# Four-layer decoder with cross-attention, self-attention, gated convolution and expert feed-forwards

A Trainium2 kernel in raw Bass, and a series of changes to it. Each change is traced through the code, then its result is given.

The kernel keeps the residual of 1024 tokens by 256 features in SBUF as `core.x` and runs twelve blocks over it, each made of several `Stage`s. Inside a stage an `nc.Block()` gives each engine its own program: DMA queues load weights and context, TensorE multiplies and transposes into PSUM banks, ScalarE takes exponentials and copies, and VectorE handles biases, masks, maxima and sums. The attention stages loop with `Fori` over batches or token tiles. Semaphores whose waits count up from zero order producers and consumers within a stage. When a stage ends, its semaphores are cleared and freed, all engines meet at a barrier, and its SBUF and PSUM tensors are released for the next stage.

## The inputs

The reference program's inputs, by name, type and shape:

~~~text
x: float32 [16, 64, 256]
ctx_1024: float32 [16, 1601, 256]
mask_Bx1xS2_ik0: int32 [16, 1, 1601]
mask_Bx1x1xS2_ik0: int32 [16, 1, 1, 1601]
L0_xattn_ln_g: float32 [256]
L0_xattn_ln_b: float32 [256]
L0_xattn_cln_g: float32 [256]
L0_xattn_cln_b: float32 [256]
L0_xattn_Wq: float32 [256, 1024]
L0_xattn_Wkv: float32 [256, 128]
L0_xattn_Wo: float32 [1024, 256]
L0_xattn_Wff1: float32 [256, 2048]
L0_xattn_Wff2: float32 [1024, 256]
L0_attn_w_qkv: float32 [256, 768]
L0_attn_w_out: float32 [256, 256]
L0_ffn_weight: float32 [256, 256]
L0_ffn_bias: float32 [256]
L1_xattn_Wq: float32 [256, 256]
L1_xattn_bq: float32 [256]
L1_xattn_Wk: float32 [256, 256]
L1_xattn_bk: float32 [256]
L1_xattn_Wv: float32 [256, 256]
L1_xattn_bv: float32 [256]
L1_xattn_Wo: float32 [256, 256]
L1_xattn_bo: float32 [256]
L1_attn_w_att_val: float32 [16, 16, 16]
L1_attn_wv_w: float32 [256, 256]
L1_attn_wv_b: float32 [256]
L1_attn_out_w: float32 [256, 256]
L1_attn_out_b: float32 [256]
L1_ffn_shared_up: float32 [1, 256, 1024]
L1_ffn_shared_down: float32 [1, 1024, 256]
L1_ffn_routed_up: float32 [8, 256, 1024]
L1_ffn_routed_down: float32 [8, 1024, 256]
L1_ffn_router_w: float32 [256, 8]
L2_xattn_Wq: float32 [256, 256]
L2_xattn_bq: float32 [256]
L2_xattn_Wk: float32 [256, 256]
L2_xattn_bk: float32 [256]
L2_xattn_Wv: float32 [256, 256]
L2_xattn_bv: float32 [256]
L2_xattn_Wp: float32 [256, 256]
L2_xattn_bp: float32 [256]
L2_xattn_scale: float32 [1]
L2_attn_W_in: float32 [256, 768]
L2_attn_b_in: float32 [768]
L2_attn_short_w: float32 [768, 3]
L2_attn_short_b: float32 [768]
L2_attn_inner_w: float32 [256, 4]
L2_attn_inner_b: float32 [256]
L2_attn_W_out: float32 [256, 256]
L2_attn_b_out: float32 [256]
L2_ffn_norm_scale: float32 [256]
L2_ffn_w_router: float32 [8, 256]
L2_ffn_w_up: float32 [8, 1408, 256]
L2_ffn_w_down: float32 [8, 256, 704]
L3_xattn_Wq: float32 [256, 256]
L3_xattn_bq: float32 [256]
L3_xattn_Wk: float32 [256, 256]
L3_xattn_bk: float32 [256]
L3_xattn_Wv: float32 [256, 256]
L3_xattn_bv: float32 [256]
L3_xattn_Wo: float32 [256, 256]
L3_xattn_bo: float32 [256]
L3_attn_W_qkv: float32 [768, 256]
L3_attn_W_out: float32 [256, 256]
L3_ffn_Wg: float32 [256, 8]
L3_ffn_bg: float32 [8]
L3_ffn_W1: float32 [8, 256, 1024]
L3_ffn_b1: float32 [8, 1024]
L3_ffn_W2: float32 [8, 1024, 256]
L3_ffn_b2: float32 [8, 256]
~~~

## The kernel

This version passes the check below. Parts that the changes do not touch are left out, as marked.

~~~python
from contextlib import ExitStack
import numpy as np
import concourse.bass as bass
from concourse import mybir
F32 = mybir.dt.float32
I32 = mybir.dt.int32
ALU = mybir.AluOpType
ACT = mybir.ActivationFunctionType
AX = mybir.AxisListType
P = 128
B, S, D, H = 16, 64, 256, 16
T = B * S
NT = T // P
DC = D // P
DH = D // H
KEYS = 1601
KT = -(-KEYS // P)
TAIL = KEYS - (KT - 1) * P
BANK = 512
UNITS = H // 2
EPS = 1e-5
MASKED = -float(2**30)
def cols(n, step):
    return [(a, min(step, n - a)) for a in range(0, n, step)]
def keys_in(t):
    return TAIL if t == KT - 1 else P
class Core:
    def __init__(self, nc, dram, ctx):
        self.nc, self.dram = nc, dram
        self.stage = 0
        def sb(name, shape, dt=F32):
            return ctx.enter_context(nc.sbuf_tensor(name, shape, dt))
        self.x = sb("x_res", [P, NT, D])
        self.xn = sb("x_norm", [P, NT, D])
        self.xnt = sb("x_norm_t", [P, DC, T])
        self.gates = sb("gates", [P, NT, 16])
        self.ident = sb("ident", [P, P])
        self.ones = sb("ones", [P, P])
        self.head_of_pair = sb("head_of_pair", [P, 2])
class Stage:
    def __init__(self, core, name):
        core.stage += 1
        self.nc, self.ctx, self.name = core.nc, ExitStack(), f"{name}{core.stage}"
        self.sems = []
    def sb(self, name, shape, dt=F32):
        return self.ctx.enter_context(self.nc.sbuf_tensor(f"{self.name}_{name}", shape, dt))
    def banks(self, name, n, dt=F32):
        return [self.ctx.enter_context(self.nc.psum_tensor(f"{self.name}_{name}{i}", [P, BANK], dt)) for i in range(n)]
    def sem(self, name):
        self.sems.append(self.nc.alloc_semaphore(name=f"{self.name}_{name}"))
        return self.sems[-1]
    def __enter__(self):
        self.ctx.__enter__()
        return self
    def __exit__(self, *e):
        if e[0] is None:
            self.nc.clear_and_free_semaphores(self.sems)
            self.nc.all_engine_barrier()
        return self.ctx.__exit__(*e)
def load_residual(core):
    nc, d = core.nc, core.dram
    with Stage(core, "load") as s:
        loaded = s.sem("loaded")
        ones_set = s.sem("ones_set")
        with nc.Block() as block:
            @block.sync
            def _(sp):
                sp.dma_start(core.x[:, :, :], d["x"].rearrange("(t p) d -> p t d", p=P)).then_inc(loaded, 16)
                sp.dma_start(core.ident[:, :], d["c_ident"]).then_inc(loaded, 16)
                sp.dma_start(core.head_of_pair[:, :], d["c_head_of_pair"]).then_inc(loaded, 16)
                sp.wait_ge(loaded, 48)
            @block.vector
            def _(dve):
                dve.memset(core.ones[:, :], 1.0).then_inc(ones_set, 1)
                dve.wait_ge(ones_set, 1)
def store_residual(core):
    nc, d = core.nc, core.dram
    with Stage(core, "store") as s:
        stored = s.sem("stored")
        with nc.Block() as block:
            @block.sync
            def _(sp):
                sp.dma_start(d["out"].rearrange("(t p) d -> p t d", p=P), core.x[:, :, :]).then_inc(stored, 16)
                sp.wait_ge(stored, 16)
def normalise(core, src, rms=False, gamma=None, beta=None, eps=EPS):
    nc, d = core.nc, core.dram
    dst = core.xn
    with Stage(core, "norm") as s:
# ... lines 89 to 103 left out
            def _(sp):
                if gamma:
                    sp.dma_start(affine[:, 0, :], d[gamma].rearrange("(c p) -> p c", p=P),
                                 allow_slow_non_contiguous=True).then_inc(loaded, 16)
                    sp.wait_ge(loaded, 16)
                if beta:
                    sp.dma_start(affine[:, 1, :], d[beta].rearrange("(c p) -> p c", p=P),
                                 allow_slow_non_contiguous=True).then_inc(loaded, 16)
                    sp.wait_ge(loaded, 32)
# ... lines 113 to 138 left out
            def _(pe):
                for g in range(NT // 4):
                    for c in range(DC):
                        pe.wait_ge(scaled_done, 4 * g + 4)
                        for k in range(4):
                            t = 4 * g + k
                            mm = pe.transpose(turned[g * DC + c][:, k * P:(k + 1) * P],
                                              scaled[:, t, c * P:(c + 1) * P], core.ident[:, :])
                        mm.then_inc(turned_done, 1)
# ... lines 148 to 166 left out
def project_and_add(core, heads, chunks, weight, bias=None):
    nc, d = core.nc, core.dram
    with Stage(core, "proj") as s:
# ... lines 170 to 174 left out
        with nc.Block() as block:
            @block.sync
            def _(sp):
                sp.dma_start(w[:, :, :], d[weight].rearrange("(c p) f -> p c f", p=P)).then_inc(loaded, 16)
                if bias:
                    sp.dma_start(bias_rows[:, :], d[bias].partition_broadcast(P)).then_inc(loaded, 16)
                sp.wait_ge(loaded, 16 * n_loads)
            @block.tensor
            def _(pe):
                pe.wait_ge(loaded, 16 * n_loads)
                for t in range(NT):
                    if t >= 4:
                        pe.wait_ge(added, t - 3)
                    for c in range(chunks):
                        mm = pe.matmul(acc[t % 4][:, 0:D], heads[:, c, t * P:(t + 1) * P], w[:, c, :],
                                       start=(c == 0), stop=(c == chunks - 1))
                    mm.then_inc(projected, 1)
            @block.vector
            def _(dve):
                if bias:
                    dve.wait_ge(loaded, 16 * n_loads)
                    dve.tensor_tensor(core.x[:, :, :], core.x[:, :, :],
                                      bias_rows[:, :].unsqueeze(1).broadcast_to([P, NT, D]), ALU.add).then_inc(biased, 1)
                    dve.wait_ge(biased, 1)
                for t in range(NT):
                    dve.wait_ge(projected, t + 1)
                    dve.tensor_tensor(core.x[:, t, :], core.x[:, t, :], acc[t % 4][:, 0:D], ALU.add).then_inc(added, 1)
                dve.wait_ge(added, NT)
def self_attention(core, heads, wq, wk, wv, bv=None, rope=False, causal=False):
    nc, d = core.nc, core.dram
    halves = 2 if rope else 1
    with Stage(core, "self") as s:
# ... lines 207 to 237 left out
        with nc.Block() as block:
            @block.sync
            def _(sp):
                sp.dma_start(w_q[:, :, :], d[wq].rearrange("(c p) f -> p c f", p=P)).then_inc(loaded, 16)
                sp.dma_start(w_v[:, :, :], d[wv].rearrange("(c p) f -> p c f", p=P)).then_inc(loaded, 16)
                if wk:
                    sp.dma_start(w_k[:, :, :], d[wk].rearrange("(c p) f -> p c f", p=P)).then_inc(loaded, 16)
                if bv:
                    sp.dma_start(v_bias[:, :], d[bv].partition_broadcast(P)).then_inc(loaded, 16)
                if rope:
                    sp.dma_start(wave[:, :, :], d["c_wave"]).then_inc(loaded, 16)
                if causal:
                    sp.dma_start(later[:, :], d["c_later"]).then_inc(loaded, 16)
                sp.wait_ge(loaded, 16 * n_loads)
            @block.tensor
            def _(pe):
                pe.wait_ge(loaded, 16 * n_loads)
                with pe.Fori(0, NT) as i:
# ... lines 256 to 292 left out
                    for j in range(2):
                        pe.wait_ge(turn_copied, 2 * i + j + 1)
                        pe.wait_ge(v_copied, i + 1)
                        for u in range(UNITS):
                            mm = pe.matmul(mixed_ps[:, j * D + u * 32:j * D + (u + 1) * 32], probs_t[:, j, u, :],
                                           v[:, j, u * 32:(u + 1) * 32], start=True, stop=True)
                        mm.then_inc(weighed, 1)
                    for j in range(2):
                        pe.wait_ge(mixed_done, 4 * i + 2 * j + 2)
                        mm = pe.transpose(qk_ps[:, j * P:(j + 1) * P], mixed[:, j, :, :], core.ident[:, :])
                    mm.then_inc(mixed_turned, 1)
            @block.scalar
            def _(act):
                with act.Fori(0, NT) as i:
# ... lines 307 to 315 left out
                    if not bv:
                        act.activation(v[:, :, :], v_ps[0:S, :], ACT.Copy).then_inc(v_copied, 1)
                    for j in range(2):
                        act.wait_ge(shift_done, 2 * i + j + 1)
# ... lines 320 to 325 left out
            def _(dve):
# ... lines 327 to 330 left out
                with dve.Fori(0, NT) as i:
# ... lines 332 to 355 left out
                    if bv:
                        dve.wait_ge(v_projected, i + 1)
                        dve.tensor_tensor(v[:, :, :], v_ps[0:S, :].rearrange("p (j f) -> p j f", j=2),
                                          v_bias[0:S, :].unsqueeze(1).broadcast_to([S, 2, D]), ALU.add).then_inc(v_copied, 1)
                    for j in range(2):
                        dve.wait_ge(scored, 2 * i + j + 1)
                        score = score_ps[j][:, :].rearrange("p (u s) -> p u s", u=UNITS)
                        if causal:
                            dve.tensor_tensor(shifted[:, j], score,
                                              later[:, :].unsqueeze(1).broadcast_to([P, UNITS, S]), ALU.add).then_inc(masked, 1)
                            dve.wait_ge(masked, 2 * i + j + 1)
                            score = shifted[:, j]
# ... lines 368 to 376 left out
                    for j in range(2):
# ... lines 378 to 380 left out
                        for h2 in range(2):
                            rows = slice(S * h2, S * h2 + S)
                            dve.tensor_tensor(mixed[rows, j, :, :], out[rows, :, h2, :],
                                              share[rows, j, :].unsqueeze(2).broadcast_to([S, UNITS, DH]),
                                              ALU.mult).then_inc(mixed_done, 1)
                    dve.wait_ge(mixed_turned, i + 1)
                    dve.tensor_copy(heads[:, 0:2, bass.ds(i * P, P)].rearrange("p h (j s) -> p h j s", j=2),
                                    qk_ps[:, 0:2 * P].rearrange("p (j h s) -> p h j s", j=2, h=2)).then_inc(heads_out, 1)
                dve.wait_ge(heads_out, NT)
def cross_attention(core, heads, wq, wk, wv, bq=None, bk=None, bv=None, mask=None, mask_cols=None, mask_values=False,
# ... lines 391 to 399 left out
    with Stage(core, "cross") as s:
# ... lines 401 to 436 left out
        NKC = len(key_cols)
# ... lines 438 to 453 left out
        with nc.Block() as block:
            @block.sync
            def _(sp):
# ... lines 457 to 472 left out
                with sp.Fori(0, B) as b:
                    if shared:
                        sp.wait_ge(ctx_turned, n_turns * b)
                    else:
                        sp.wait_ge(v_projected, KT * b)
                    if shared:
                        rows = d["ctx"][bass.ds(b, 1), :, :].rearrange("b n f -> (b n) f")
                        sp.dma_start(ctx_raw[:, 0:KT - 1, :],
                                     rows[0:(KT - 1) * P, :].rearrange("(t p) f -> p t f", p=P)).then_inc(raw_in, 16)
                        sp.dma_start(ctx_raw[0:TAIL, KT - 1, :], rows[(KT - 1) * P:KEYS, :]).then_inc(raw_in, 16)
                    else:
                        sp.dma_start(ctx_t[:, :, :], d["ctx_t"][bass.ds(b, 1), :, :].rearrange(
                            "b (c p) n -> p (b c) n", p=P)).then_inc(raw_in, 16)
                    if mask:
                        sp.wait_ge(kept, 2 * b)
                        sp.dma_start(mask_int[:, :], d[mask][bass.ds(b, 1), :].rearrange(
                            "b n -> (b n)").partition_broadcast(P)).then_inc(mask_in, 16)
                        sp.dma_start(keep_int[:, :], d[mask_cols][bass.ds(b, 1), :, :].rearrange(
                            "b p t -> p (b t)")).then_inc(mask_in, 16)
                    if not shared:
                        sp.wait_ge(mixed_done, UNITS * b)
                        sp.wait_ge(k_copied, k_pieces * (b + 1))
                        for a in range(4):
                            sp.dma_start(k_rows[0:32, :, :].rearrange("p (c a) n -> p c a n", a=4)[:, :, a, :],
                                         k_t[32 * a:32 * a + 32, :, :]).then_inc(k_placed, 16)
                        if mask:
                            sp.wait_ge(row_ready, b + 1)
                            sp.wait_ge(rows_set, 4)
                            for u in range(UNITS):
                                sp.dma_start(k_rows[kd:kd + 1, u, :], mask_row[:, :]).then_inc(k_placed, 16)
                sp.wait_ge(raw_in, 16 * (2 if shared else 1) * B)
                if not shared:
                    sp.wait_ge(k_placed, n_placed * B)
            if mask_values:
                @block.gpsimd
                def _(pool):
                    with pool.Fori(0, B) as b:
                        pool.wait_ge(kept, 2 * (b + 1))
                        pool.wait_ge(v_copied, KT * (b + 1))
                        whole, last = v[:, 0:KT - 1, :, :], v[0:TAIL, KT - 1, :, :]
                        pool.tensor_tensor(whole[:, :, :, 0:dv], whole[:, :, :, 0:dv],
                                           keep_cols[:, 0:KT - 1].unsqueeze(2).unsqueeze(3).broadcast_to(
                                               [P, KT - 1, nk, dv]), ALU.mult).then_inc(v_masked, 1)
                        pool.tensor_tensor(last[:, :, 0:dv], last[:, :, 0:dv],
                                           keep_cols[0:TAIL, KT - 1:KT].unsqueeze(2).broadcast_to([TAIL, nk, dv]),
                                           ALU.mult).then_inc(v_masked, 1)
            @block.tensor
            def _(pe):
                pe.wait_ge(loaded, 16 * n_loads)
                pe.wait_ge(rows_set, 3)
                def scores(b, u):
                    for n, (a, w) in enumerate(key_cols):
                        if n >= 2:
                            pe.wait_ge(part_found, NKC * (UNITS * b + u) + n - 1)
                        elif u >= 1:
                            pe.wait_ge(part_found, NKC * (UNITS * b + u) + n - 1)
                        rows = kd + extra - 1
                        pe.matmul(score_ps[n % 2][:, 0:w], q_rows[0:rows, u, :, :],
                                  k_rows[0:rows, u % nk, a:a + w], start=True, stop=True).then_inc(scored, 1)
                def place_top(b, u):
                    pe.wait_ge(top_found, UNITS * b + u + 1)
                    pe.matmul(proj_ps[0][kd:kd + extra, 0:P], top_cols[:, 2 - extra:2], core.ident[:, :],
                              start=True, stop=True, tile_position=(0, kd)).then_inc(top_turned, 1)
                with pe.Fori(0, B) as b:
                    if shared:
                        pe.wait_ge(normed, KT * (b + 1))
                        n = 0
                        for c in range(DC):
                            for t0, k in key_groups:
                                if n >= 2:
                                    pe.wait_ge(ctx_placed, n_turns * b + n - 1)
                                for t in range(t0, t0 + k):
                                    m = keys_in(t)
                                    mm = pe.transpose(proj_ps[n % 2][:, (t - t0) * P:(t - t0) * P + m],
                                                      ctx_raw[0:m, t, c * P:(c + 1) * P], core.ident[0:m, 0:m])
# ... lines 548 to 554 left out
                    mm.then_inc(q_projected, 1)
                    if not shared:
                        pe.wait_ge(raw_in, 16 * (b + 1))
                    n = 0
                    for c2 in range(1 if shared else DC):
                        m = kd if shared else P
                        for a, w in key_cols:
                            if n >= 2:
                                pe.wait_ge(k_copied, k_pieces * b + n - 1)
                            for c in range(DC):
                                mm = pe.matmul(proj_ps[n % 2][0:m, 0:w], w_k[:, c, c2 * P:c2 * P + m],
                                               ctx_t[:, c, a:a + w], start=(c == 0), stop=(c == DC - 1))
                            mm.then_inc(k_projected, 1)
                            n += 1
                    nv = dv if shared else D
                    for t in range(KT):
                        if t >= 2:
                            pe.wait_ge(v_copied, KT * b + t - 1)
                        m = keys_in(t)
                        for c in range(DC):
                            mm = pe.matmul(score_ps[t % 2][0:m, 0:nv], ctx_t[:, c, t * P:t * P + m], w_v[:, c, :],
                                           start=(c == 0), stop=(c == DC - 1))
                        mm.then_inc(v_projected, 1)
                    pe.wait_ge(v_copied, KT * (b + 1))
                    if mask_values:
                        pe.wait_ge(v_masked, 2 * (b + 1))
                    pe.wait_ge(k_copied, k_pieces * (b + 1))
                    if not shared:
                        pe.wait_ge(k_placed, n_placed * (b + 1))
                    pe.wait_ge(q_split, q_cuts * (b + 1))
                    scores(b, 0)
                    place_top(b, 0)
                    for u in range(UNITS):
                        pe.wait_ge(top_placed, UNITS * b + u + 1)
                        for g, (t0, k) in enumerate(key_groups):
                            n = len(key_groups) * u + g
                            if n >= 3:
                                pe.wait_ge(exp_done, len(key_groups) * UNITS * b + n - 2)
                            for t in range(t0, t0 + k):
                                m = keys_in(t)
                                mm = pe.matmul(weight_ps[n % 3][0:m, (t - t0) * P:(t - t0 + 1) * P],
                                               k_rows[:, u % nk, t * P:t * P + m], q_rows[:, u, :, :],
                                               start=True, stop=True)
                            mm.then_inc(weighed, 1)
# ... lines 599 to 602 left out
                        for t in range(KT):
                            g = [i for i, (t0, k) in enumerate(key_groups) if t0 <= t < t0 + k][0]
                            pe.wait_ge(exp_done, len(key_groups) * (UNITS * b + u) + g + 1)
                            m = keys_in(t)
                            mm = pe.matmul(mixed_ps[:, 0:dv + 1], probs[0:m, t, :], v[0:m, t, u % nk, :],
                                           start=(t == 0), stop=(t == KT - 1))
                            if t == KT // 2 and u + 1 < UNITS:
                                place_top(b, u + 1)
                        mm.then_inc(mixed_done, 1)
                    pe.wait_ge(mixed_out, 2 * UNITS * (b + 1))
                    for c in range(out_chunks):
# ... lines 614 to 619 left out
            def _(act):
                act.wait_ge(loaded, 16 * n_loads)
                with act.Fori(0, B) as b:
# ... lines 623 to 633 left out
                    if not mask:
                        n = 0
                        for c2 in range(1 if shared else DC):
                            for a, w in key_cols:
                                act.wait_ge(k_projected, k_pieces * b + n + 1)
                                if shared:
                                    act.activation(k_rows[0:kd, 0, a:a + w], proj_ps[n % 2][0:kd, 0:w],
                                                   ACT.Copy).then_inc(k_copied, 1)
                                else:
                                    act.activation(k_t[:, c2, a:a + w], proj_ps[n % 2][:, 0:w], ACT.Identity,
                                                   bias=bias_cols[:, 1, c2:c2 + 1]).then_inc(k_copied, 1)
                                n += 1
                    if shared:
                        for t in range(KT):
                            m = keys_in(t)
                            act.wait_ge(v_projected, KT * b + t + 1)
                            act.activation(v[0:m, t, 0, 0:dv], score_ps[t % 2][0:m, 0:dv], ACT.Copy).then_inc(v_copied, 1)
                    for u in range(UNITS):
                        for g, (t0, k) in enumerate(key_groups):
# ... lines 653 to 658 left out
            def _(dve):
                dve.memset(k_rows[kd:kd + extra, :, :], 1.0).then_inc(rows_set, 1)
                dve.memset(v[:, :, :, dv:dv + 1], 1.0).then_inc(rows_set, 1)
                dve.memset(q_rows[kd:kd + extra, :, :, :], 1.0).then_inc(rows_set, 1)
                dve.memset(top_cols[:, :], 1.0).then_inc(rows_set, 1)
                dve.wait_ge(loaded, 16 * n_loads)
                dve.wait_ge(rows_set, 4)
                if scale:
                    dve.tensor_scalar(q_scale[:, :], core.head_of_pair[:, :], scale_col[:, 0:1], None,
# ... lines 668 to 672 left out
                with dve.Fori(0, B) as b:
# ... lines 674 to 694 left out
                    if mask:
                        dve.wait_ge(mask_in, 32 * (b + 1))
                        dve.wait_ge(k_placed, n_placed * b)
                        if mask_values:
                            dve.wait_ge(v_masked, 2 * b)
                        dve.tensor_scalar(keep[:, :], mask_int[:, :], 0, None, ALU.not_equal).then_inc(kept, 1)
                        dve.tensor_scalar(keep_cols[:, :], keep_int[:, :], 0, None, ALU.not_equal).then_inc(kept, 1)
                        dve.wait_ge(kept, 2 * (b + 1))
                        dve.tensor_scalar(mask_row[:, :], keep[0:1, :], -MASKED, MASKED, ALU.mult,
                                          ALU.add).then_inc(row_ready, 1)
                    dve.wait_ge(q_projected, b + 1)
                    if shared:
# ... lines 707 to 719 left out
                    if mask:
                        n = 0
                        for c2 in range(DC):
                            for a, w in key_cols:
                                dve.wait_ge(k_projected, k_pieces * b + n + 1)
                                dve.scalar_tensor_tensor(out=k_t[:, c2, a:a + w], in0=proj_ps[n % 2][:, 0:w],
                                                         scalar=bias_cols[:, 1, c2:c2 + 1], in1=keep[:, a:a + w],
                                                         op0=ALU.add, op1=ALU.mult).then_inc(k_copied, 1)
                                n += 1
                    if not shared:
                        for t in range(KT):
                            m = keys_in(t)
                            dve.wait_ge(v_projected, KT * b + t + 1)
                            dve.tensor_tensor(v[0:m, t, :, 0:dv],
                                              score_ps[t % 2][0:m, 0:D].rearrange("p (u f) -> p u f", u=UNITS),
                                              v_bias[0:m, :].rearrange("p (u f) -> p u f", u=UNITS),
                                              ALU.add).then_inc(v_copied, 1)
                    def find_top(u):
                        for n, (a, w) in enumerate(key_cols):
# ... lines 739 to 744 left out
                    def put_top(u):
                        dve.wait_ge(top_turned, UNITS * b + u + 1)
                        dve.tensor_copy(q_rows[kd:kd + extra, u, :, :], proj_ps[0][kd:kd + extra, 0:P]).then_inc(top_placed, 1)
                    find_top(0)
                    put_top(0)
                    for u in range(UNITS):
                        if u + 1 < UNITS:
                            find_top(u + 1)
                            put_top(u + 1)
                        dve.wait_ge(mixed_done, UNITS * b + u + 1)
                        dve.reciprocal(share[:, u:u + 1], mixed_ps[:, dv:dv + 1]).then_inc(share_done, 1)
                        dve.wait_ge(share_done, UNITS * b + u + 1)
                        for h2 in range(2):
# ... lines 758 to 765 left out
def choose_experts(core, router, bias=None, experts=8, first=2, by_score=False, at=0):
    nc, d = core.nc, core.dram
    E = experts
# ... lines 769 to 783 left out
        def over_tile(a):
            return a.unsqueeze(1).broadcast_to([P, NT] + list(a.shape[1:]))
        with nc.Block() as block:
            @block.sync
            def _(sp):
                sp.dma_start(w[:, :, :], d[router].rearrange("(c p) e -> p c e", p=P)).then_inc(loaded, 16)
                sp.dma_start(lower[:, :, :], d["c_lower"]).then_inc(loaded, 16)
                if bias:
                    sp.dma_start(bias_rows[:, :], d[bias].partition_broadcast(P)).then_inc(loaded, 16)
                sp.wait_ge(loaded, 16 * n_loads)
            @block.tensor
            def _(pe):
                pe.wait_ge(loaded, 16 * n_loads)
                for t in range(NT):
                    for c in range(DC):
                        mm = pe.matmul(logit[:, t * E:(t + 1) * E], core.xnt[:, c, t * P:(t + 1) * P], w[:, c, :],
                                       start=(c == 0), stop=(c == DC - 1))
                mm.then_inc(routed, 1)
            @block.scalar
            def _(act):
                act.wait_ge(step, 3)
                act.activation(prob[:, :, :], prob[:, :, :], ACT.Exp).then_inc(exp_done, 1)
# ... lines 806 to 808 left out
                def chain(i):
                    n[0] += 1
                    i.then_inc(step, 1)
                    dve.wait_ge(step, n[0])
# ... lines 813 to 837 left out
def feed_forward(core, up, down, hidden, experts, func, paired=False, up_bias=None, down_bias=None, gated=True,
# ... lines 839 to 841 left out
    NF = len(pieces)
    TH = T // BANK
# ... lines 844 to 846 left out
    with Stage(core, "ffn") as s:
# ... lines 848 to 864 left out
        with nc.Block() as block:
# ... lines 866 to 988 left out
            @block.gpsimd
            def _(pool):
                with pool.Fori(0, experts) as e:
                    pool.wait_ge(up_done, n_up * (e + 1))
                    pool.nop().then_inc(up_used, 1)
                    pool.wait_ge(out_done, n_bias + NT * (e + 1))
                    pool.nop().then_inc(down_used, 1)
def quantised_linear(core, weight, bias, grid_max=448.0, least=1e-12):
    nc, d = core.nc, core.dram
# ... lines 998 to 1017 left out
            def _(sp):
                sp.dma_start(w[:, :, :], d[weight].rearrange("(c p) f -> p c f", p=P)).then_inc(loaded, 16)
                sp.dma_start(bias_rows[:, :], d[bias].partition_broadcast(P)).then_inc(loaded, 16)
                sp.wait_ge(loaded, 32)
            @block.tensor
            def _(pe):
                pe.wait_ge(step, 2)
                for n in range(2):
                    mm = pe.transpose(turn_ps[0:1, n * P:(n + 1) * P], peak[:, n:n + 1], core.ident[:, :])
                mm.then_inc(peaks_turned, 1)
                pe.wait_ge(step, 6)
                pe.matmul(cast_ps[:, 0:2], core.ones[0:1, :], row[:, :], start=True, stop=True).then_inc(rows_cast, 1)
                pe.wait_ge(step, 19)
                for t in range(NT):
                    if t >= 4:
                        pe.wait_ge(added, t - 3)
                    for c in range(DC):
                        mm = pe.matmul(out_ps[t % 4][:, 0:D], quant[0][:, c, t * P:(t + 1) * P], quant[1][:, c, :],
                                       start=(c == 0), stop=(c == DC - 1))
                    mm.then_inc(projected, 1)
# ... lines 1038 to 1072 left out
def gated_convolution(core, mixed):
    nc, d = core.nc, core.dram
    CH = 3 * DC
    PAD = 3
    G = CH * (T // BANK)
    with Stage(core, "conv") as s:
# ... lines 1079 to 1090 left out
        with nc.Block() as block:
            @block.sync
            def _(sp):
                sp.dma_start(w_in[:, :, :], d["L2_attn_W_in"].rearrange("(c p) f -> p c f", p=P)).then_inc(loaded, 16)
                for dst, name in ((in_bias[:, :], "L2_attn_b_in"), (short_b[:, :], "L2_attn_short_b"),
                                  (inner_b[:, :], "L2_attn_inner_b")):
                    sp.dma_start(dst, d[name].rearrange("(c p) -> p c", p=P),
                                 allow_slow_non_contiguous=True).then_inc(loaded, 16)
                for dst, name in ((short_w[:, :, :], "L2_attn_short_w"), (inner_w[:, :, :], "L2_attn_inner_w")):
                    sp.dma_start(dst, d[name].rearrange("(c p) k -> p c k", p=P),
                                 allow_slow_non_contiguous=True).then_inc(loaded, 16)
                sp.wait_ge(loaded, 96)
            @block.gpsimd
            def _(pool):
                pool.memset(z[:, :, :, 0:PAD], 0.0).then_inc(padded, 1)
                pool.memset(kv[:, :, :, 0:PAD], 0.0).then_inc(padded, 1)
                pool.wait_ge(padded, 2)
            @block.tensor
            def _(pe):
                pe.wait_ge(loaded, 96)
                n = 0
                for ch in range(CH):
                    for h in range(T // BANK):
                        if n >= 4:
                            pe.wait_ge(copied, n - 3)
                        for c in range(DC):
                            mm = pe.matmul(ps[n % 4][:, :], w_in[:, c, ch * P:(ch + 1) * P],
                                           core.xnt[:, c, h * BANK:(h + 1) * BANK], start=(c == 0), stop=(c == DC - 1))
                        mm.then_inc(projected, 1)
                        n += 1
            @block.scalar
            def _(act):
                act.wait_ge(loaded, 96)
                n = 0
                for ch in range(CH):
                    for h in range(T // BANK):
                        act.wait_ge(projected, n + 1)
                        nb = BANK // S
                        act.activation(z[:, ch, h * nb:(h + 1) * nb, PAD:],
                                       ps[n % 4][:, :].rearrange("p (b s) -> p b s", s=S), ACT.Identity,
                                       bias=in_bias[:, ch:ch + 1]).then_inc(copied, 1)
                        n += 1
            @block.vector
            def _(dve):
                dve.wait_ge(loaded, 96)
                dve.wait_ge(padded, 2)
                def taps(dst, src, w, bias, done, before):
                    K = w.shape[1]
# ... lines 1139 to 1142 left out
                        else:
                            dve.wait_ge(done, before + k)
                            dve.scalar_tensor_tensor(out=dst, in0=part, scalar=w[:, k:k + 1], in1=dst, op0=ALU.mult,
                                                     op1=ALU.add).then_inc(done, 1)
                for ch in range(CH):
                    dve.wait_ge(copied, 2 * ch + 2)
                    taps(conv[:, ch], z[:, ch], short_w[:, ch, :], short_b[:, ch:ch + 1], short_done, 3 * ch)
                dve.wait_ge(short_done, 3 * CH)
                for c in range(DC):
                    dve.tensor_tensor(kv[:, c, :, PAD:], conv[:, DC + c], conv[:, 2 * DC + c], ALU.mult).then_inc(kv_done, 1)
                dve.wait_ge(kv_done, DC)
                for c in range(DC):
                    taps(conv[:, DC + c], kv[:, c], inner_w[:, c, :], inner_b[:, c:c + 1], inner_done, 4 * c)
                dve.wait_ge(inner_done, 4 * DC)
                for c in range(DC):
                    dve.tensor_tensor(mixed[:, c, :], conv[:, c].rearrange("p b s -> p (b s)"),
                                      conv[:, DC + c].rearrange("p b s -> p (b s)"), ALU.mult).then_inc(mixed_done, 1)
                dve.wait_ge(mixed_done, DC)
def build(nc, dram, stages=range(12)):
    with ExitStack() as ctx:
        core = Core(nc, dram, ctx)
        load_residual(core)
        def with_heads(chunks, attend, weight, bias=None):
            with nc.sbuf_tensor(f"heads{core.stage}", [P, chunks, T], F32) as heads:
                attend(heads)
                project_and_add(core, heads, chunks, weight, bias)
        def layer0_cross():
            normalise(core, core.x)
            normalise(core, core.xn, gamma="L0_xattn_ln_g", beta="L0_xattn_ln_b")
            with_heads(8, lambda h: cross_attention(
                core, h, "L0_xattn_Wq", "L0_xattn_Wk", "L0_xattn_Wv", context_gamma="L0_xattn_cln_g",
                context_beta="L0_xattn_cln_b"), "L0_xattn_Wo")
            feed_forward(core, "L0_xattn_Wff1", "L0_xattn_Wff2", 4 * D, 1, ACT.Silu, paired=True, gated=False)
        def cross(p, mask=None, mask_cols=None, mask_values=False, scale=None):
            normalise(core, core.x)
            with_heads(2, lambda h: cross_attention(
                core, h, p + "Wq", p + "Wk", p + "Wv", p + "bq", p + "bk", p + "bv", mask=mask, mask_cols=mask_cols,
                mask_values=mask_values, scale=scale), p + "Wo", p + "bo")
        def layer0_self():
            normalise(core, core.x)
            with_heads(2, lambda h: self_attention(core, h, "L0_attn_wq", "L0_attn_wk", "L0_attn_wv"), "L0_attn_w_out")
        def layer0_ffn():
            normalise(core, core.x)
            quantised_linear(core, "L0_ffn_weight", "L0_ffn_bias")
        def layer1_self():
            normalise(core, core.x)
            with_heads(2, lambda h: self_attention(core, h, "L1_attn_wq", None, "L1_attn_wv", bv="L1_attn_wv_b"),
                       "L1_attn_out_w", "L1_attn_out_b")
        def layer1_ffn():
            normalise(core, core.x)
            choose_experts(core, "L1_ffn_router_w", first=2, at=1)
            feed_forward(core, "L1_ffn_up", "L1_ffn_down", 1024, 9, ACT.Gelu, first_gate_one=True, add_norm=True)
        def layer2_conv():
            normalise(core, core.x)
            with_heads(2, lambda h: gated_convolution(core, h), "L2_attn_W_out", "L2_attn_b_out")
        def layer2_ffn():
            normalise(core, core.x)
            normalise(core, core.xn, rms=True, gamma="L2_ffn_norm_scale", eps=1e-6)
            choose_experts(core, "L2_ffn_w_router", first=2, by_score=True)
            feed_forward(core, "L2_ffn_w_up", "L2_ffn_w_down", 704, 8, ACT.Silu, paired=True, add_norm=True)
        def layer3_self():
            normalise(core, core.x)
            with_heads(2, lambda h: self_attention(core, h, "L3_attn_wq", "L3_attn_wk", "L3_attn_wv", rope=True,
                                                   causal=True), "L3_attn_W_out")
        def layer3_ffn():
            normalise(core, core.x)
            choose_experts(core, "L3_ffn_Wg", bias="L3_ffn_bg", first=1)
            feed_forward(core, "L3_ffn_W1", "L3_ffn_W2", 1024, 8, ACT.Silu, up_bias="L3_ffn_b1", down_bias="L3_ffn_b2")
        run = [
            layer0_cross, layer0_self, layer0_ffn,
            lambda: cross("L1_xattn_", mask="mask1", mask_cols="mask1_cols", mask_values=True), layer1_self, layer1_ffn,
            lambda: cross("L2_xattn_", scale="L2_xattn_scale"), layer2_conv, layer2_ffn,
            lambda: cross("L3_xattn_", mask="mask3", mask_cols="mask3_cols"), layer3_self, layer3_ffn,
        ]
        for n in stages:
            run[n]()
        store_residual(core)
def lay_out(a):
    o = {}
    o["x"] = a["x"].reshape(T, D)
    o["ctx"] = a["ctx_1024"]
    o["ctx_t"] = a["ctx_1024"].transpose(0, 2, 1)
    for n, name in (("1", "mask_Bx1xS2_ik0"), ("3", "mask_Bx1x1xS2_ik0")):
        m = a[name].reshape(B, KEYS)
        o["mask" + n] = m
        o[f"mask{n}_cols"] = np.pad(m, ((0, 0), (0, KT * P - KEYS))).reshape(B, KT, P).transpose(0, 2, 1)
    def pair_rows(w):
        return w.reshape(UNITS, 2, DH, D).transpose(1, 0, 2, 3).reshape(D, D)
    for k in ("ln_g", "ln_b", "cln_g", "cln_b", "Wq"):
        o["L0_xattn_" + k] = a["L0_xattn_" + k]
    o["L0_xattn_Wk"], o["L0_xattn_Wv"] = a["L0_xattn_Wkv"][:, :64], a["L0_xattn_Wkv"][:, 64:]
    o["L0_xattn_Wo"] = a["L0_xattn_Wo"].reshape(4, 2, 2, 64, D).transpose(0, 2, 1, 3, 4).reshape(1024, D)
    o["L0_xattn_Wff1"], o["L0_xattn_Wff2"] = a["L0_xattn_Wff1"][None], a["L0_xattn_Wff2"][None]
    w = a["L0_attn_w_qkv"]
    o["L0_attn_wq"], o["L0_attn_wk"], o["L0_attn_wv"] = w[:, :D], w[:, D:2 * D], w[:, 2 * D:]
    o["L0_attn_w_out"] = pair_rows(a["L0_attn_w_out"])
    o["L0_ffn_weight"], o["L0_ffn_bias"] = a["L0_ffn_weight"].T, a["L0_ffn_bias"]
    for p, out in (("L1_xattn_", "o"), ("L2_xattn_", "p"), ("L3_xattn_", "o")):
        for k in ("Wq", "Wk", "Wv"):
            o[p + k] = a[p + k].T
        for k in ("bq", "bk", "bv"):
            o[p + k] = a[p + k]
        o[p + "Wo"], o[p + "bo"] = pair_rows(a[p + "W" + out].T), a[p + "b" + out]
    o["L2_xattn_scale"] = a["L2_xattn_scale"]
    o["L1_attn_wq"] = np.zeros((D, D), a["L1_attn_w_att_val"].dtype)
    for h in range(H):
        o["L1_attn_wq"][h * DH:(h + 1) * DH, h * DH:(h + 1) * DH] = a["L1_attn_w_att_val"][h]
    o["L1_attn_wv"], o["L1_attn_wv_b"] = a["L1_attn_wv_w"].T, a["L1_attn_wv_b"]
    o["L1_attn_out_w"], o["L1_attn_out_b"] = pair_rows(a["L1_attn_out_w"].T), a["L1_attn_out_b"]
    o["L1_ffn_up"] = np.concatenate([a["L1_ffn_shared_up"], a["L1_ffn_routed_up"]])
    o["L1_ffn_down"] = np.concatenate([a["L1_ffn_shared_down"], a["L1_ffn_routed_down"]])
    o["L1_ffn_router_w"] = a["L1_ffn_router_w"]
    for k in ("W_in", "b_in", "short_w", "short_b", "inner_w", "inner_b", "W_out", "b_out"):
        o["L2_attn_" + k] = a["L2_attn_" + k]
    o["L2_ffn_norm_scale"] = a["L2_ffn_norm_scale"]
    o["L2_ffn_w_router"] = a["L2_ffn_w_router"].T
    o["L2_ffn_w_up"], o["L2_ffn_w_down"] = a["L2_ffn_w_up"].transpose(0, 2, 1), a["L2_ffn_w_down"].transpose(0, 2, 1)
    w = a["L3_attn_W_qkv"].T
    swap = np.arange(D) ^ 1
    o["L3_attn_wq"] = np.concatenate([w[:, :D], w[:, :D][:, swap]], axis=1)
    o["L3_attn_wk"] = np.concatenate([w[:, D:2 * D], w[:, D:2 * D][:, swap]], axis=1)
    o["L3_attn_wv"], o["L3_attn_W_out"] = w[:, 2 * D:], pair_rows(a["L3_attn_W_out"].T)
    for k in ("Wg", "bg", "W1", "W2", "b2"):
        o["L3_ffn_" + k] = a["L3_ffn_" + k]
    o["L3_ffn_b1"] = a["L3_ffn_b1"].reshape(8, 8, P).transpose(0, 2, 1)
    o["c_ident"] = np.eye(P, dtype=np.float32)
    o["c_head_of_pair"] = (np.arange(P)[:, None] // DH % 2 == np.arange(2)[None, :]).astype(np.float32)
    o["c_lower"] = np.broadcast_to(np.tril(np.ones((8, 8), np.float32), -1), (P, 8, 8))
    o["c_later"] = np.where(np.arange(S)[None, :] > np.arange(P)[:, None] % S, np.float32(-1e30), np.float32(0))
    freqs = 1.0 / 10000.0 ** (np.arange(0, DH, 2) / DH)
    angle = np.arange(S)[None, :] * freqs[np.arange(P) % DH // 2][:, None]
    sign = np.where(np.arange(P) % 2 == 0, -1.0, 1.0)[:, None]
    o["c_wave"] = np.stack([np.cos(angle), np.sin(angle) * sign], axis=1).astype(np.float32)
    return {k: np.ascontiguousarray(v) for k, v in o.items()}
def kernel(**inputs):
    import concourse.bacc as bacc
    from concourse.bass_utils import run_bass_kernel_spmd
    arrays = lay_out({k: np.asarray(v) for k, v in inputs.items()})
    nc = bacc.Bacc("TRN2", target_bir_lowering=False, num_devices=1)
    dram = {k: nc.dram_tensor(f"in_{k}", v.shape, mybir.dt.from_np(v.dtype), kind="ExternalInput").ap()
            for k, v in arrays.items()}
    dram["out"] = nc.dram_tensor("out_x", (T, D), F32, kind="ExternalOutput").ap()
    build(nc, dram)
    r = run_bass_kernel_spmd(nc, [{f"in_{k}": v for k, v in arrays.items()}], core_ids=[0])
    return r.results[0]["out_x"].reshape(B, S, D)
~~~

## The check

Each version is built for the chip and then run in the instruction-level simulator with its race detector on. The run must end, and the outputs must be finite and agree with the reference within bounds. A version can fail by a data race (a PSUM bank conflict among them), a semaphore race, a deadlock, NaN or inf, wrong values, a read of memory that it has not written, or a refusal by the build. The simulator fills memory that was never written with NaN and refuses most reads of bytes that still belong to an earlier tile.

## Change 1, to the kernel above

~~~diff
--- before.py
+++ after.py
@@ -41,21 +41,16 @@
     def __init__(self, core, name):
         core.stage += 1
         self.nc, self.ctx, self.name = core.nc, ExitStack(), f"{name}{core.stage}"
-        self.sems = []
     def sb(self, name, shape, dt=F32):
         return self.ctx.enter_context(self.nc.sbuf_tensor(f"{self.name}_{name}", shape, dt))
     def banks(self, name, n, dt=F32):
         return [self.ctx.enter_context(self.nc.psum_tensor(f"{self.name}_{name}{i}", [P, BANK], dt)) for i in range(n)]
     def sem(self, name):
-        self.sems.append(self.nc.alloc_semaphore(name=f"{self.name}_{name}"))
-        return self.sems[-1]
+        return self.ctx.enter_context(self.nc.semaphore(f"{self.name}_{name}"))
     def __enter__(self):
         self.ctx.__enter__()
         return self
     def __exit__(self, *e):
-        if e[0] is None:
-            self.nc.clear_and_free_semaphores(self.sems)
-            self.nc.all_engine_barrier()
         return self.ctx.__exit__(*e)
 def load_residual(core):
     nc, d = core.nc, core.dram
@@ -1158,7 +1153,7 @@
                     dve.tensor_tensor(mixed[:, c, :], conv[:, c].rearrange("p b s -> p (b s)"),
                                       conv[:, DC + c].rearrange("p b s -> p (b s)"), ALU.mult).then_inc(mixed_done, 1)
                 dve.wait_ge(mixed_done, DC)
-def build(nc, dram, stages=range(12)):
+def build(nc, dram, stages=12):
     with ExitStack() as ctx:
         core = Core(nc, dram, ctx)
         load_residual(core)
@@ -1214,7 +1209,7 @@
             lambda: cross("L2_xattn_", scale="L2_xattn_scale"), layer2_conv, layer2_ffn,
             lambda: cross("L3_xattn_", mask="mask3", mask_cols="mask3_cols"), layer3_self, layer3_ffn,
         ]
-        for n in stages:
+        for n in (range(stages) if isinstance(stages, int) else stages):
             run[n]()
         store_residual(core)
 def lay_out(a):
@@ -1274,14 +1269,17 @@
     sign = np.where(np.arange(P) % 2 == 0, -1.0, 1.0)[:, None]
     o["c_wave"] = np.stack([np.cos(angle), np.sin(angle) * sign], axis=1).astype(np.float32)
     return {k: np.ascontiguousarray(v) for k, v in o.items()}
-def kernel(**inputs):
+def program(arrays, stages=12):
     import concourse.bacc as bacc
-    from concourse.bass_utils import run_bass_kernel_spmd
-    arrays = lay_out({k: np.asarray(v) for k, v in inputs.items()})
     nc = bacc.Bacc("TRN2", target_bir_lowering=False, num_devices=1)
     dram = {k: nc.dram_tensor(f"in_{k}", v.shape, mybir.dt.from_np(v.dtype), kind="ExternalInput").ap()
             for k, v in arrays.items()}
     dram["out"] = nc.dram_tensor("out_x", (T, D), F32, kind="ExternalOutput").ap()
-    build(nc, dram)
+    build(nc, dram, stages)
+    return nc
+def kernel(**inputs):
+    from concourse.bass_utils import run_bass_kernel_spmd
+    arrays = lay_out({k: np.asarray(v) for k, v in inputs.items()})
+    nc = program(arrays)
     r = run_bass_kernel_spmd(nc, [{f"in_{k}": v for k, v in arrays.items()}], core_ids=[0])
     return r.results[0]["out_x"].reshape(B, S, D)
~~~

The change takes each stage's semaphores from `nc.semaphore` through the stage's context, removes `clear_and_free_semaphores` and `all_engine_barrier` from `Stage.__exit__`, lets `stages` be an integer, and moves the build into `program`. Two things are to be checked: whether every semaphore reads zero when a later stage first uses it, and whether every engine has finished a stage's buffers before the next stage reuses them.

In the kernel `sem` appends each semaphore to `self.sems`, and `self.nc.clear_and_free_semaphores(self.sems)` zeroes that list when the stage ends. Now a semaphore leaves through `self.ctx.__exit__(*e)`, which hands its number back with the count still on it: `loaded` of `load_residual` stands at 48, `projected` of `project_and_add` at `NT` = 8. The Trainium skill's big-picture page gives a core 256 semaphores, of which some are reserved, and the stages share the rest, so used ones return.

The second `cross_attention` receives such a `weighed`. With a mask set, ScalarE skips the key copies and comes to the exponentials of `weight_ps`. The leftover count lets it read `weight_ps[0]` while TensorE still has 26 value matmuls (13 tiles by `DC` = 2), the scores and `top_placed` ahead of the first write there that `weighed` counts. The bank still belongs to a tile of an earlier stage, such as `turned` of the preceding `normalise`.

`Stage.__exit__` also loses `all_engine_barrier`. The read above needs only the leftover count.

Verdict: it reads memory that it has not written, or goes out of bounds.

Result: the version read memory that it had not written, or went out of bounds.

~~~text
RuntimeError: Attempt to read data for psum tensor cross13_weight_ps0 (id: 61) accessed memory that's potentially conflicting with
  - norm12_turned2 (line 47, 
~~~

## Change 2, to the kernel above

This one passes the check and is taken as given; a later change starts from it.

~~~diff
--- before.py
+++ after.py
@@ -1158,7 +1158,7 @@
                     dve.tensor_tensor(mixed[:, c, :], conv[:, c].rearrange("p b s -> p (b s)"),
                                       conv[:, DC + c].rearrange("p b s -> p (b s)"), ALU.mult).then_inc(mixed_done, 1)
                 dve.wait_ge(mixed_done, DC)
-def build(nc, dram, stages=range(12)):
+def build(nc, dram, stages=12):
     with ExitStack() as ctx:
         core = Core(nc, dram, ctx)
         load_residual(core)
@@ -1214,7 +1214,7 @@
             lambda: cross("L2_xattn_", scale="L2_xattn_scale"), layer2_conv, layer2_ffn,
             lambda: cross("L3_xattn_", mask="mask3", mask_cols="mask3_cols"), layer3_self, layer3_ffn,
         ]
-        for n in stages:
+        for n in (range(stages) if isinstance(stages, int) else stages):
             run[n]()
         store_residual(core)
 def lay_out(a):
~~~

## Change 3, to the kernel above

~~~diff
--- before.py
+++ after.py
@@ -489,33 +489,32 @@
                             "b n -> (b n)").partition_broadcast(P)).then_inc(mask_in, 16)
                         sp.dma_start(keep_int[:, :], d[mask_cols][bass.ds(b, 1), :, :].rearrange(
                             "b p t -> p (b t)")).then_inc(mask_in, 16)
-                    if not shared:
-                        sp.wait_ge(mixed_done, UNITS * b)
-                        sp.wait_ge(k_copied, k_pieces * (b + 1))
-                        for a in range(4):
-                            sp.dma_start(k_rows[0:32, :, :].rearrange("p (c a) n -> p c a n", a=4)[:, :, a, :],
-                                         k_t[32 * a:32 * a + 32, :, :]).then_inc(k_placed, 16)
-                        if mask:
-                            sp.wait_ge(row_ready, b + 1)
-                            sp.wait_ge(rows_set, 4)
-                            for u in range(UNITS):
-                                sp.dma_start(k_rows[kd:kd + 1, u, :], mask_row[:, :]).then_inc(k_placed, 16)
                 sp.wait_ge(raw_in, 16 * (2 if shared else 1) * B)
-                if not shared:
-                    sp.wait_ge(k_placed, n_placed * B)
-            if mask_values:
+            if not shared:
                 @block.gpsimd
                 def _(pool):
+                    if mask_values:
+                        pool.wait_ge(rows_set, 3)
                     with pool.Fori(0, B) as b:
-                        pool.wait_ge(kept, 2 * (b + 1))
-                        pool.wait_ge(v_copied, KT * (b + 1))
-                        whole, last = v[:, 0:KT - 1, :, :], v[0:TAIL, KT - 1, :, :]
-                        pool.tensor_tensor(whole[:, :, :, 0:dv], whole[:, :, :, 0:dv],
-                                           keep_cols[:, 0:KT - 1].unsqueeze(2).unsqueeze(3).broadcast_to(
-                                               [P, KT - 1, nk, dv]), ALU.mult).then_inc(v_masked, 1)
-                        pool.tensor_tensor(last[:, :, 0:dv], last[:, :, 0:dv],
-                                           keep_cols[0:TAIL, KT - 1:KT].unsqueeze(2).broadcast_to([TAIL, nk, dv]),
-                                           ALU.mult).then_inc(v_masked, 1)
+                        pool.wait_ge(mixed_done, UNITS * b)
+                        pool.wait_ge(k_copied, k_pieces * (b + 1))
+                        for a in range(4):
+                            pool.dma_start(
+                                k_rows[0:32, :, :].rearrange("p (c a) n -> p c a n", a=4)[:, :, a, :],
+                                k_t[32 * a:32 * a + 32, :, :]).then_inc(k_placed, 16)
+                        if mask:
+                            pool.wait_ge(row_ready, b + 1)
+                            for u in range(UNITS):
+                                pool.dma_start(k_rows[kd:kd + 1, u, :], mask_row[:, :]).then_inc(k_placed, 16)
+                        if mask_values:
+                            pool.wait_ge(v_copied, KT * (b + 1))
+                            pool.wait_ge(kept, 2 * (b + 1))
+                            for t in range(KT):
+                                n = keys_in(t)
+                                pool.tensor_scalar(v[0:n, t, :, 0:dv], v[0:n, t, :, 0:dv], keep_cols[0:n, t:t + 1],
+                                                   None, ALU.mult).then_inc(v_masked, 1)
+                    pool.wait_ge(k_placed, 16 * B * (4 + (UNITS if mask else 0)))
+            n_placed = 16 * (4 + (UNITS if mask else 0))
             @block.tensor
             def _(pe):
                 pe.wait_ge(loaded, 16 * n_loads)
@@ -577,7 +576,7 @@
                         mm.then_inc(v_projected, 1)
                     pe.wait_ge(v_copied, KT * (b + 1))
                     if mask_values:
-                        pe.wait_ge(v_masked, 2 * (b + 1))
+                        pe.wait_ge(v_masked, KT * (b + 1))
                     pe.wait_ge(k_copied, k_pieces * (b + 1))
                     if not shared:
                         pe.wait_ge(k_placed, n_placed * (b + 1))
~~~

The change moves the DMAs into `k_rows` from the sync queue to the gpsimd queue and masks `v` there with one `tensor_scalar` per key tile. Two things are to be checked: whether each `mask_row` DMA into `k_rows` follows the memset counted by `rows_set`, and whether Vector's wait on `v_masked` covers every read of `keep_cols` before the next batch overwrites it.

`k_rows[kd:kd + extra, :, :]` is set by the first of four Vector memsets, each adding 1 to `rows_set`. Vector stops at `dve.wait_ge(rows_set, 4)` before its batch loop, and the `mask_row` write that adds to `row_ready` lies inside that loop. GpSimd issues the eight `mask_row` DMAs after `pool.wait_ge(row_ready, b + 1)`, so they stand behind all four memsets, also where `mask_values` is off and the pool itself skips `rows_set`. Vector rewrites `mask_row` once `k_placed` reaches 192 per batch, 16 times 4 + 8; the Trainium skill's DMA page says the full count means the data has landed.

`keep_cols` now has 13 reads per batch, each adding 1 to `v_masked`, while Vector still waits for `2 * b`. At b = 1 that wait alone covers 2 of the 13. Vector has by then also passed `dve.wait_ge(mixed_done, UNITS * b + u + 1)` at 8 for batch 0, and TensorE issued those matmuls after `pe.wait_ge(v_masked, KT * (b + 1))` at 13. Every batch repeats this: `mixed_done` at 8b stands behind `v_masked` at 13b, so each read precedes the overwrite.

Verdict: it passes the check.

Result: the version passed the check.

## Change 4, on top of change 2

~~~diff
--- before.py
+++ after.py
@@ -47,8 +47,7 @@
     def banks(self, name, n, dt=F32):
         return [self.ctx.enter_context(self.nc.psum_tensor(f"{self.name}_{name}{i}", [P, BANK], dt)) for i in range(n)]
     def sem(self, name):
-        self.sems.append(self.nc.alloc_semaphore(name=f"{self.name}_{name}"))
-        return self.sems[-1]
+        return self.ctx.enter_context(self.nc.semaphore(f"{self.name}_{name}"))
     def __enter__(self):
         self.ctx.__enter__()
         return self
@@ -1274,14 +1273,17 @@
     sign = np.where(np.arange(P) % 2 == 0, -1.0, 1.0)[:, None]
     o["c_wave"] = np.stack([np.cos(angle), np.sin(angle) * sign], axis=1).astype(np.float32)
     return {k: np.ascontiguousarray(v) for k, v in o.items()}
-def kernel(**inputs):
+def program(arrays, stages=12):
     import concourse.bacc as bacc
-    from concourse.bass_utils import run_bass_kernel_spmd
-    arrays = lay_out({k: np.asarray(v) for k, v in inputs.items()})
     nc = bacc.Bacc("TRN2", target_bir_lowering=False, num_devices=1)
     dram = {k: nc.dram_tensor(f"in_{k}", v.shape, mybir.dt.from_np(v.dtype), kind="ExternalInput").ap()
             for k, v in arrays.items()}
     dram["out"] = nc.dram_tensor("out_x", (T, D), F32, kind="ExternalOutput").ap()
-    build(nc, dram)
+    build(nc, dram, stages)
+    return nc
+def kernel(**inputs):
+    from concourse.bass_utils import run_bass_kernel_spmd
+    arrays = lay_out({k: np.asarray(v) for k, v in inputs.items()})
+    nc = program(arrays)
     r = run_bass_kernel_spmd(nc, [{f"in_{k}": v for k, v in arrays.items()}], core_ids=[0])
     return r.results[0]["out_x"].reshape(B, S, D)
~~~

The change makes `Stage.sem` take semaphores from `nc.semaphore` through the stage's context, leaves `Stage.__exit__` as it was, and moves the build into `program`. Two things are to be checked: whether `clear_and_free_semaphores(self.sems)` is a valid call on the list it now receives, and whether every semaphore reads zero when a later stage first waits on it.

`self.sems = []` stays in `__init__`, but `sem` now returns `self.ctx.enter_context(...)` and appends nothing. At every exit without an exception `clear_and_free_semaphores(self.sems)` is therefore called on an empty list: it names no semaphore and zeroes none. The numbers go back afterwards, through `self.ctx.__exit__(*e)`. `all_engine_barrier()` still holds the engines together, but it alters no count.

So a stage leaves its totals standing, such as 48 on `loaded` of `load_residual` and `NT` = 8 on `added` of `project_and_add`, and later stages are handed these numbers. The Trainium skill's DMA page asks for 0 at a semaphore's first DMA use, and the waits here all count from zero.

In the second `cross_attention`, `weighed` starts on such a total. ScalarE, past the key copies because a mask is set, takes the first exponential from `weight_ps[0]`. TensorE's first write there that `weighed` counts stands behind `v_copied` at 13, `k_placed` and `top_placed`. The bank still belongs to a tile of an earlier stage, such as `turned` of the preceding `normalise`, so the read falls on bytes that `weight_ps[0]` has not yet received; a chip would exponentiate stale values.

Verdict: it reads memory that it has not written, or goes out of bounds.

Result: the version read memory that it had not written, or went out of bounds.

~~~text
RuntimeError: Attempt to read data for psum tensor cross13_weight_ps0 (id: 61) accessed memory that's potentially conflicting with
  - norm12_turned2 (line 48, 
~~~
